# A change to a kernel

A Trainium2 kernel in raw Bass. Each change is traced through the code before it is run; then its result is given, and at the end why.

## The inputs

From the reference program:

~~~python
kernel_name = 'mk_conv_seq_d1_conv_nhwc256_r2_3cfb64'
_drawn_inputs = setup_inputs
def setup_inputs(seed: int=0):
    np.random.seed(seed)
    _w = jnp.asarray
    def _rec_inputs():
        import jax
        import jax.numpy as jnp
        _gk = jax.random.key(seed)
        x = -0.0003929 + 0.9999 * jax.random.normal(jax.random.fold_in(_gk, 1), (16, 32, 32, 128), jnp.float32)
        return x
    x = _rec_inputs()
    def _L0_conv_setup():
        import math
        import jax, jax.numpy as jnp
        import numpy as np
        B, H, W, C = (16, 32, 32, 128)
        _POS = [(-1, -1), (-1, 0), (-1, 1), (0, -1), (0, 0), (0, 1), (1, -1), (1, 0), (1, 1)]
        def _local_attn(hn, w_qkv, b_qkv):
            Bb, Hh, Ww, Cc = hn.shape
            qkv = jnp.einsum('bhwc,dc->bhwd', hn, w_qkv) + b_qkv
            q, k, v = jnp.split(qkv, 3, axis=-1)
            kp = jnp.pad(k, ((0, 0), (1, 1), (1, 1), (0, 0)))
            vp = jnp.pad(v, ((0, 0), (1, 1), (1, 1), (0, 0)))
            scale = 1.0 / math.sqrt(Cc)
            scores = jnp.stack([(q * kp[:, 1 + dy:1 + dy + Hh, 1 + dx:1 + dx + Ww, :]).sum(-1) for dy, dx in _POS], axis=-1) * scale
            w = jax.nn.softmax(scores, axis=-1)
            out = jnp.zeros_like(v)
            for i, (dy, dx) in enumerate(_POS):
                out = out + w[..., i:i + 1] * vp[:, 1 + dy:1 + dy + Hh, 1 + dx:1 + dx + Ww, :]
            return out
        key = jax.random.key(seed)
        ks = jax.random.split(key, 6)
        return {'h': jax.random.normal(ks[0], (B, H, W, C), jnp.float32), 'w_perc': jax.random.normal(ks[1], (3 * C, 1, 3, 3), jnp.float32) * 0.1, 'b_perc': jnp.zeros((3 * C,), jnp.float32), 'w_up1': jax.random.normal(ks[2], (2 * C, 3 * C, 1, 1), jnp.float32) * 0.02, 'b_up1': jnp.zeros((2 * C,), jnp.float32), 'w_up2': jax.random.normal(ks[3], (C, 2 * C, 1, 1), jnp.float32) * 0.02, 'b_up2': jnp.zeros((C,), jnp.float32), 'w_qkv': jax.random.normal(ks[4], (3 * C, C), jnp.float32) * 0.02, 'b_qkv': jnp.zeros((3 * C,), jnp.float32)}
    _L0_conv_all = _L0_conv_setup()
    _L0_conv_in = {k: v for k, v in _L0_conv_all.items() if k in ('w_perc', 'b_perc', 'w_up1', 'b_up1', 'w_up2', 'b_up2', 'w_qkv', 'b_qkv')}
    del _L0_conv_all
    return {'x': x, 'L0_conv_w_perc': _L0_conv_in['w_perc'], 'L0_conv_b_perc': _L0_conv_in['b_perc'], 'L0_conv_w_up1': _L0_conv_in['w_up1'], 'L0_conv_b_up1': _L0_conv_in['b_up1'], 'L0_conv_w_up2': _L0_conv_in['w_up2'], 'L0_conv_b_up2': _L0_conv_in['b_up2'], 'L0_conv_w_qkv': _L0_conv_in['w_qkv'], 'L0_conv_b_qkv': _L0_conv_in['b_qkv']}
def setup_inputs(seed=0):
    import zlib
    import numpy as np
    out = dict(_drawn_inputs(seed))
    spreads = {'L0_conv_b_perc': (0.0, 0.8),
     'L0_conv_b_up1': (0.0, 0.524),
     'L0_conv_b_up2': (0.0, 0.1),
     'L0_conv_b_qkv': (0.0, 0.1)}
    factors = {'L0_conv_w_perc': 3.011, 'L0_conv_w_up1': 2.804}
    for name, (base, spread) in spreads.items():
        noise = np.random.default_rng([zlib.crc32(name.encode()), seed]).standard_normal(out[name].shape)
        drawn = base * np.exp(spread * noise) if base else spread * noise
        out[name] = jnp.asarray(drawn.astype(out[name].dtype))
    for name, factor in factors.items():
        out[name] = (out[name] * factor).astype(out[name].dtype)
    return out
~~~

## The kernel

This version passes the check below. Parts that the changes do not touch are left out, as marked.

~~~python
from contextlib import ExitStack
import numpy as np
import concourse.bass as bass
from concourse import mybir
from concourse.alu_op_type import AluOpType as ALU
ACT = mybir.ActivationFunctionType
AX = mybir.AxisListType
F32 = mybir.dt.float32
F32R = mybir.dt.float32r
BF16 = mybir.dt.bfloat16
P = 128
B, H, W, C = 16, 32, 32, 128
PIX = H * W
TR = P // W
T = H // TR
CH = 512
NCH = PIX // CH
HID = 2 * C
# ... lines 19 to 23 left out
VT = C + 1
# ... lines 25 to 27 left out
WIN = W // K4
S = H * WIN
NJ = 6
ROWW = WIN + 2
PLANE = H * ROWW
M_PLACE = {1: (0, 0), 3: (0, S), 2: (1, 0), 4: (1, S), 0: (2, 0), 5: (2, S)}
M_ORDER = (1, 3, 2, 4, 0, 5)
T_PLACE = {j: i for i, j in enumerate(M_ORDER)}
# ... lines 36 to 59 left out
def build(nc, x_planes, x_rows, w_perc, b_perc, w1_c, b_up1, w2_c, b_up2, wqk_c, wv_c, b_qkv, ident_bf_c,
          mask_c, zero_c, out):
    with ExitStack() as ctx:
        def sb(name, shape, dt=F32):
            return ctx.enter_context(nc.sbuf_tensor(name, shape, dt))
        def sem(name):
            return ctx.enter_context(nc.semaphore(name))
        def psum(name, banks):
            return ctx.enter_context(nc.psum_tensor(name, [P, banks, CH], F32))
        m_ps = psum("m_ps", 3)
        s_ps = psum("s_ps", 2)
        work = psum("work", 3)
# ... lines 72 to 74 left out
        bp = sb("bp", [P, 3])
        b1 = sb("b1", [P, 2])
        b2 = sb("b2", [P, 1])
        bqk = sb("bqk", [P, 2])
        bv = sb("bv", [P, C])
        w1T = sb("w1T", [P, 3, HID])
        w2T = sb("w2T", [P, 2 * C])
        wqk_in = sb("wqk_in", [P, 2, C])
        wv_in = sb("wv_in", [P, C])
        wvT = sb("wvT", [P, VT])
        wqk = sb("wqk", [P, C])
# ... lines 86 to 89 left out
        b1eff = sb("b1eff", [P, 2])
        bq_s = sb("bq_s", [P, 1])
        wg = sb("wg", [P, 3, 3, 3])
        primer = sb("primer", [P, 1])
        whi = sb("whi", [P, NJ, 3, HID], F32R)
        wlo = sb("wlo", [P, NJ, 3, HID], F32R)
# ... lines 96 to 101 left out
        thi = sb("thi", [P, 2, NJ, S], F32R)
        tlo = sb("tlo", [P, 2, NJ, S], F32R)
        m13 = sb("m13", [P, CH])
        ps_sb = sb("ps_sb", [P, CH])
        ru_sb = sb("ru_sb", [P, CH])
# ... lines 107 to 110 left out
        w2hi = sb("w2hi", [P, 2 * C], F32R)
        w2lo = sb("w2lo", [P, 2 * C], F32R)
        h_hi = sb("h_hi", [P, PIX], F32R)
        h_lo = sb("h_lo", [P, PIX], F32R)
        wqk_hi = sb("wqk_hi", [P, C], F32R)
        wqk_lo = sb("wqk_lo", [P, C], F32R)
        h_around = sb("h_around", [P, 2, W + PIX + W])
# ... lines 118 to 142 left out
        acc = [m_ps[:, :, 0:HID], by_row(work_flat[:, 0:3 * HID]), by_row(s_flat[:, 0:3 * HID])]
# ... lines 144 to 151 left out
        biases_in = sem("biases_in")
# ... lines 153 to 156 left out
        zeroed = sem("zeroed")
        wt_ready = sem("wt_ready")
        wt_copied = sem("wt_copied")
        b1_ready = sem("b1_ready")
        b1_done = sem("b1_done")
        z_base_done = sem("z_base_done")
        filters_done = sem("filters_done")
        diag_done = sem("diag_done")
# ... lines 165 to 170 stand in the diff
        whi_done = sem("whi_done")
        wlo_done = sem("wlo_done")
        wlo_dve_done = sem("wlo_dve_done")
        primed = sem("primed")
        bq_wide_done = sem("bq_wide_done")
        consts_done = sem("consts_done")
        m_ready = sem("m_ready")
# ... lines 178 to 182 left out
        thi_done = sem("thi_done")
        m13_done = sem("m13_done")
# ... lines 185 to 190 left out
        ps_done = sem("ps_done")
        ru_done = sem("ru_done")
        y_part_done = sem("y_part_done")
        y_done = sem("y_done")
        h_done = sem("h_done")
        v_done = sem("v_done")
# ... lines 197 to 205 left out
        tlo_done = sem("tlo_done")
# ... lines 207 to 209 left out
        w2hi_done = sem("w2hi_done")
        wa_hi_done = sem("wa_hi_done")
        wa_lo_done = sem("wa_lo_done")
        w2lo_done = sem("w2lo_done")
# ... lines 214 to 219 left out
        def p_blocks(row, tiles=range(T)):
            for dk in range(3):
                shift, near = divmod(row + dk - 1, TR)
                first, end = max(tiles[0], -shift), min(tiles[-1] + 1, T - shift)
# ... lines 224 to 243 left out
        def v_bank(n, part):
            if is_last(n):
                return (m_ps[:, 2, :], work[:, 1, :], m_ps[:, 0, :])[part]
            return work[:, (1, 2, 0)[part], :]
        def o_bank(n, g):
            if isinstance(n, int) and n >= B:
                return ((work[:, 2, :], work[:, 0, :]), (m_ps[:, 1, :], m_ps[:, 2, :]),
                        (work[:, 1, :], m_ps[:, 0, :]))[n - B][g]
# ... lines 252 to 257 stand in the diff
        @block.sync
        def _(sp):
            def load(dst, src, **kw):
                sp.dma_start(dst, src, **kw).then_inc(weights_in, 16)
            def load_planes(n, par):
                sp.dma_start(xp[:, par, :, :, :].rearrange("p k r w -> p (k r w)"), x_planes[n]).then_inc(
                    x_loaded[par], 16)
            def load_rows(n, par):
                sp.dma_start(xr[:, par, :], x_rows[n]).then_inc(xr_loaded[par], 16)
            sp.dma_start(w1T[:, :, :].rearrange("p m d -> p (m d)"), w1_c).then_inc(first_in, 16)
            load_planes(0, 0)
            load(w2T[:, :], w2_c)
            load(wqk_in[:, :, :].rearrange("p j c -> p (j c)"), wqk_c)
# ... lines 271 to 276 stand in the diff
            load_rows(0, 0)
            load_rows(1, 1)
            def store_out(n):
                for g in range(2):
                    sp.wait_ge(o_done, n * 2 - 5 + g)
                    sp.dma_start(out[n - 3][:, g * CH:(g + 1) * CH],
                                 o_sb[:, g * CH:(g + 1) * CH]).then_inc(stored[g], 16)
            def store_late():
                for i, (n, g) in enumerate(LATE):
                    sp.wait_ge(o_done, (B - 3) * 2 + i + 1)
# ... lines 287 to 292 left out
            def body(n, par, conv, attn, store, more):
# ... lines 294 to 297 left out
                if attn and (not isinstance(n, int) or n + 1 < B):
                    sp.wait_ge(h_done, n * 2)
                    load_rows(n + 1, 1 - par)
                if store and from_image(n, 3):
                    store_out(n)
            steady(sp, body, store_late)
            for g in range(2):
                sp.wait_ge(stored[g], 16 * (B + g))
        @block.tensor
        def _(pe):
# ... lines 308 to 317 stand in the diff
                for dy in range(3):
                    pe.wait_ge(diag_done, 3 * dy + 3)
                    for m in range(3):
                        last = pe.matmul(acc[1][:, dy, :], diag[:, m, dy, :], w1T[:, m, :], start=(m == 0),
                                         stop=(m == 2))
                last.then_inc(tap1_done, 1)
            def small_weights():
                pe.wait_ge(weights_in, 16 * N_W)
                wq, wk = wqk_in[:, 0, :], wqk_in[:, 1, :]
                pe.matmul(work[:, 2, P:2 * P], wq, wk, start=True, stop=True)
                pe.matmul(work[:, 2, 2 * P:2 * P + 1], wq, bqk[:, 1:2], start=True, stop=True)
                pe.matmul(work[:, 2, 2 * P + 1:2 * P + 2], wk, bqk[:, 0:1], start=True, stop=True)
                pe.wait_ge(biases_in, 48)
                for g in range(2):
                    for m in range(3):
                        last = pe.matmul(work[:, 2, g:g + 1], w1T[:, m, g * P:(g + 1) * P], bp[:, m:m + 1],
# ... lines 334 to 342 stand in the diff
                b, col = M_PLACE[j]
# ... lines 344 to 365 stand in the diff
                pe.wait_ge(hhi_done, n * 2 - 1)
# ... lines 367 to 372 stand in the diff
                    add(c, w2hi, 0, hid_lo, start=False, stop=False)
                pe.wait_ge(hhi_done, n * 2)
                for c in range(NCH):
                    add(c, w2hi, 1, hid_hi, start=False, stop=False)
                    add(c, w2lo, 1, hid_hi, start=False, stop=False)
                pe.wait_ge(hlo_done, n * 2)
                for c in range(NCH):
                    add(c, w2hi, 1, hid_lo, start=False, stop=True).then_inc(up_ready, 1)
            def project_q(n, hp, c, b):
                cols = slice(W + c * CH, W + (c + 1) * CH)
                pe.matmul(work[:, b, :], wqk[:, :], h_of(n - 1, hp)[:, cols], start=True, stop=True).then_inc(q_ready, 1)
# ... lines 384 to 394 left out
            def project_v(n, hp, part):
                for u, i in enumerate(V_PARTS[part]):
                    last = pe.matmul(v_bank(n, part)[:, u * VT:(u + 1) * VT], h_of(n - 1, hp)[:, W + i * P:W + (i + 1) * P], wvT[:, :],
                                     start=True, stop=True)
                last.then_inc(v_ready, 1)
            def score(n, hp, g):
                s = s_bank(g)[:, :, 0:NEAR]
                for u in range(4):
                    for row in range(TR):
                        q = ((4 * g + u) * TR + row) * W
                        last = pe.matmul(s[row * W:(row + 1) * W, u, :], q_sb[:, q:q + W],
                                         h_of(n - 1, hp)[:, q:q + NEAR], start=True, stop=True,
                                         skip_group_check=True)
                last.then_inc(s_ready, 1)
            def values(n, hp, g):
# ... lines 410 to 416 left out
                for i, first, end in blocks:
                    above = i * TR - 1
                    last = pe.matmul(o_bank(n, g)[:, (first - g * half) * W:(end - g * half) * W], v_of(n - 3, hp)[:, i, :],
# ... lines 420 to 422 left out
            def last_attention():
# ... lines 424 to 458 left out
                pe.wait_ge(v_done, n * 3)
                pe.wait_ge(z_done, n * 4)
                pe.wait_ge(rmax_done, n * 8 - 4)
                for g, fillers in enumerate((5, 3)):
                    for _ in range(fillers):
                        pe.matmul(s_ps[:, 0, 0:S], whi[:, M_ORDER[0], 0, 0:P], thi[:, 0, 0, :], start=True, stop=True)
                    pe.wait_ge(pt_done, (n - 2) * PLACED + 12 + 6 * g)
                    pe.wait_ge(pt_dve_done, 12 + 6 * g)
                    values(n + 2, 1, g)
            def body(n, par, conv, attn, store, more):
                def units(*which):
# ... lines 470 to 484 stand in the diff
                    pe.wait_ge(wa_lo_done, 1)
                    pe.wait_ge(zeroed, 5)
# ... lines 487 to 499 stand in the diff
                    pe.wait_ge(h_done, n * 2)
                    for part in range(3):
                        project_v(n, 1 - par, part)
# ... lines 503 to 528 stand in the diff
                if isinstance(n, int) and n == 0:
                    act.wait_ge(b1_done, 1)
                if from_image(n, 1):
                    act.wait_ge(hlo_done, n * 2 + (half - 1))
                nc.scalar.activation(hid[:, half, :].rearrange("p (r k s) -> p k r s", k=K4, s=WIN),
                                     y[:, half, :, :].rearrange("p k (r s) -> p k r s", s=WIN), ACT.Gelu,
                                     bias=b1eff[:, half:half + 1]).then_inc(hid_done, 1)
            def high_hid(n, half):
                act.wait_ge(hid_done, n * 2 + (half + 1))
                if from_image(n, 1):
                    act.wait_ge(up_ready, n * 2)
                nc.scalar.copy(hid_hi[:, half, :], hid[:, half, :]).then_inc(hhi_done, 1)
            def first_products(i):
                for dy in range(3):
                    nc.scalar.activation(acc[i][:, dy, :], w1T[:, 0, :], ACT.Copy,
                                         scale=wg[:, 0, dy, i:i + 1]).then_inc(first_done, 1)
            def prime_gelu():
                nc.scalar.activation(primer[:, :], w1T[:, 0, 0:1], ACT.Gelu).then_inc(primed, 1)
# ... lines 547 to 554 stand in the diff
            act.wait_ge(ident_in, 16)
            for dy in range(3):
                for m in range(3):
                    nc.scalar.activation(diag[:, m, dy, :], ident_bf[:, :], ACT.Copy,
                                         scale=wg[:, m, dy, 1:2]).then_inc(diag_done, 1)
            act.wait_ge(acc_done, 6)
# ... lines 561 to 581 stand in the diff
            def place_p(n, par, rows):
                if isinstance(n, int) and n == 2:
                    act.wait_ge(zeroed, 5)
                act.wait_ge(ptc_done, n * 2 - 2)
                if from_image(n, 4):
                    act.wait_ge(o_ready, n * 2 - 6)
                for row in rows:
                    place(par, row)
            def exp(n, i):
                act.wait_ge(rmax_done, n * 8 + (i - 7))
                nc.scalar.activation(p_sb[:, i, 0:KEYS], p_sb[:, i, 0:KEYS], ACT.Exp, bias=negmax[:, i:i + 1],
                                     scale=-1.0, accum_out=p_sum[:, i:i + 1]).then_inc(p_done, 1)
            def high_h(n, hp, c):
                act.wait_ge(h_done, n * 2 + (c - 1))
                if from_image(n, 2):
                    act.wait_ge(q_ready, n * 2 - 2)
                nc.scalar.copy(h_hi[:, c * CH:(c + 1) * CH],
                               h_of(n - 1, hp)[:, W + c * CH:W + (c + 1) * CH]).then_inc(h_hi_done, 1)
            def take_q(n, c):
                act.wait_ge(q_ready, n * 2 + (c - 1))
                sums = work[:, 0 if c == 0 else 2, :] if is_last(n) else s_ps[:, c, :]
                nc.scalar.activation(q_sb[:, c * CH:(c + 1) * CH], sums,
                                     ACT.Identity, bias=bq_s[:, :]).then_inc(q_done, 1)
# ... lines 605 to 614 left out
            def last():
# ... lines 616 to 622 left out
                for i in range(T):
                    exp(n, i)
                for g in range(2):
                    act.wait_ge(ptc_done, n * 2 + (g - 1))
                    if g == 0:
                        act.wait_ge(o_ready, n * 2 - 4)
# ... lines 629 to 634 stand in the diff
                    take_m13(n, 0)
# ... lines 636 to 644 stand in the diff
                    for c in range(NCH):
# ... lines 646 to 653 stand in the diff
                if conv:
                    take_m13(n, 1)
# ... lines 656 to 665 stand in the diff
            steady(act, body, last)
        @block.vector
        def _(dve):
            dve.wait_ge(filters_in, 16)
# ... lines 670 to 674 left out
            def transform_ab(n, par):
                d1, d2, d3, d4 = (xp[:, par, k, :, 1:WIN + 1] for k in range(K4))
                dve.wait_ge(x_loaded[par], n * 8 + (8 if par else 16))
                if from_image(n, 1):
                    dve.wait_ge(tlo_done, n * 2)
                nc.vector.scalar_tensor_tensor(out=rows(ab[:, 0, :]), in0=d2, scalar=-4.0, in1=d4, op0=ALU.mult,
                                               op1=ALU.add).then_inc(ab_done, 1)
                nc.vector.scalar_tensor_tensor(out=rows(ab[:, 1, :]), in0=d1, scalar=-4.0, in1=d3, op0=ALU.mult,
                                               op1=ALU.add).then_inc(ab_done, 1)
            def transform(n, par):
                dve.wait_ge(fcge_done, n * 3 + 3)
                f, c, g, e = fc[:, 0, :], fc[:, 1, :], ge[:, 0, :], ge[:, 1, :]
                for j, a, by, b in ((3, f, 2.0, c), (4, f, -2.0, c), (0, g, 4.0, c), (5, f, -4.0, e)):
                    nc.vector.scalar_tensor_tensor(out=t[:, T_PLACE[j], :], in0=a, scalar=by, in1=b, op0=ALU.mult,
                                                   op1=ALU.add).then_inc(td_done, 1)
            def low_t(n, par):
                for i, part in enumerate(T_PARTS):
                    dve.wait_ge(thi_done, n * 2 + (i + 1))
                    nc.vector.tensor_tensor(tlo[:, par, part, :], t[:, part, :], thi[:, par, part, :].bitcast(F32),
                                            ALU.subtract).then_inc(tlo_done, 1)
            def low_h(n, hp):
                for c in range(NCH):
                    cols = slice(c * CH, (c + 1) * CH)
                    dve.wait_ge(h_hi_done, n * 2 + (c - 1))
                    if from_image(n, 2):
                        dve.wait_ge(q_ready, n * 2 - 2)
                    nc.vector.tensor_tensor(h_lo[:, cols], h_of(n - 1, hp)[:, W + c * CH:W + (c + 1) * CH],
                                            h_hi[:, cols].bitcast(F32), ALU.subtract).then_inc(h_lo_done, 1)
            def low_weights(j, k):
                dve.wait_ge(whi_done, k)
                nc.vector.tensor_tensor(wlo[:, j, :, :], weff[j], whi[:, j, :, :].bitcast(F32),
                                        ALU.subtract).then_inc(wlo_dve_done, 1)
            def low_end(j, tap, by, k):
                dve.wait_ge(whi_done, k)
                nc.vector.scalar_tensor_tensor(out=wlo[:, j, :, :], in0=tap, scalar=by,
                                               in1=whi[:, j, :, :].bitcast(F32), op0=ALU.mult,
                                               op1=ALU.subtract).then_inc(wlo_dve_done, 1)
            for k, i in enumerate(TAPS):
                for m in (1, 2):
                    for dy in range(3):
# ... lines 715 to 719 left out
                        nc.vector.scalar_tensor_tensor(out=to[:, dy, :], in0=w1T[:, m, :],
                                                       scalar=wg[:, m, dy, i:i + 1], in1=acc[i][:, dy, :],
                                                       op0=ALU.mult, op1=ALU.add).then_inc(acc_done, 1)
# ... lines 723 to 727 left out
            dve.wait_ge(acc_done, 12)
            nc.vector.tensor_tensor(sum02, tap0, acc[2], ALU.add).then_inc(sums_done, 1)
            dve.wait_ge(tap1_done, 1)
            dve.wait_ge(sums_done, 1)
            nc.vector.tensor_tensor(weff[1], sum02, acc[1], ALU.add).then_inc(weff_done, 1)
# ... lines 733 to 768 stand in the diff
                    dve.wait_ge(hid_done, n * 2 + (half - 1))
                p, s, r, u = ps_sb[:, 0:S], ps_sb[:, S:CH], ru_sb[:, 0:S], ru_sb[:, S:CH]
                dve.wait_ge(ps_done, n * 2 + i)
                nc.vector.tensor_tensor(y[:, half, 0, :], p, s, ALU.add).then_inc(y_part_done, 1)
                nc.vector.scalar_tensor_tensor(out=y[:, half, 2, :], in0=s, scalar=4.0, in1=p, op0=ALU.mult,
                                               op1=ALU.add).then_inc(y_part_done, 1)
                dve.wait_ge(ru_done, n * 2 + i)
                nc.vector.scalar_tensor_tensor(out=y[:, half, 3, :], in0=u, scalar=8.0, in1=r, op0=ALU.mult,
                                               op1=ALU.add).then_inc(y_part_done, 1)
# ... lines 778 to 787 stand in the diff
                first, end = tiles[0], tiles[-1] + 1
                sums = v_bank(n, part)[:, 0:len(tiles) * VT].rearrange("p (t c) -> p t c", c=VT)
                dve.wait_ge(v_ready, n * 3 + (part - 2))
                nc.vector.tensor_tensor(v_of(n - 1, hp)[:, first:end, :], sums[:, :, 0:C],
                                        bv[:, :].unsqueeze(1).to_broadcast([P, len(tiles), C]),
                                        ALU.add).then_inc(v_done, 1)
            def add_zero_keys(n, g):
# ... lines 795 to 805 left out
            def row_max(n, hp, g, part):
                dve.wait_ge(z_done, n * 4 + (2 * g - 2))
                if part is not None:
                    take_v(n, hp, part)
                for u in range(4):
                    i = 4 * g + u
                    nc.vector.tensor_tensor_reduce(out=p_sb[:, i, 0:KEYS], in0=s_bank(g)[:, u, 0:KEYS],
                                                   in1=mask_bf[:, g + u, :], scale=-1.0, scalar=-NEG, op0=ALU.add,
                                                   op1=ALU.min, accum_out=negmax[:, i:i + 1]).then_inc(rmax_done, 1)
            def sums(n, g):
                tiles = slice(4 * g, 4 * g + 4)
                dve.wait_ge(p_done, n * 8 + (4 * g - 4))
                nc.vector.reciprocal(rsum[:, tiles], p_sum[:, tiles]).then_inc(rsum_done, 1)
            def turn_p(n, g):
# ... lines 820 to 838 left out
            def finish_last_y():
                dve.wait_ge(m_ready, B * 6)
                dve.wait_ge(y_part_done, B * 8 - 1)
                sums = m_ps[:, 2, :].rearrange("p (k s) -> p k s", k=2)
                for c in range(NCH):
                    rows = slice(c * S // 2, (c + 1) * S // 2)
                    y03 = y[:, 1, 0:4:3, rows]
                    nc.vector.tensor_tensor(y03, y03, sums[:, :, rows], ALU.add).then_inc(y_done, 1)
            def last():
# ... lines 848 to 882 left out
            def add_last_h():
                n, hp = B + 2, 1
                dve.wait_ge(o_ready, n * 2 - 4)
                for a in range(2):
                    cols = slice(CH + a * CH // 2, CH + (a + 1) * CH // 2)
                    nc.vector.tensor_tensor(o_of(n - 3)[:, cols], o_bank(n, 1)[:, a * CH // 2:(a + 1) * CH // 2],
                                            h_of(n - 3, hp)[:, W + cols.start:W + cols.stop],
                                            ALU.add).then_inc(o_done, 1)
            def sum_h(n, par, parts=range(NCH)):
# ... lines 892 to 894 left out
                for c in parts:
                    cols = slice(c * CH, (c + 1) * CH)
                    dve.wait_ge(up_ready, n * 2 + (c - 1))
                    nc.vector.scalar_tensor_tensor(out=h_of(n - 1, 1 - par)[:, W + c * CH:W + (c + 1) * CH],
# ... lines 899 to 919 stand in the diff
                if attn:
                    low_h(n, 1 - par)
# ... lines 922 to 931 stand in the diff
                if before_last(n):
                    combine_y(n, 1)
                    finish_last_y()
                    sums(n, 1)
                    for g in range(2):
                        turn_p(n, g)
# ... lines 938 to 949 left out
        def _(pool):
# ... lines 951 to 955 left out
            def differences(n, par):
# ... lines 957 to 968 left out
            def sums_ab(n):
                pool.wait_ge(ab_done, n * 2 + 2)
                nc.gpsimd.tensor_tensor(t[:, T_PLACE[1], :], ab[:, 0, :], ab[:, 1, :], ALU.add).then_inc(tp_done, 1)
                nc.gpsimd.tensor_tensor(t[:, T_PLACE[2], :], ab[:, 0, :], ab[:, 1, :],
                                        ALU.subtract).then_inc(tp_done, 1)
            def low_t(n, par, i):
                part = T_PARTS[i]
                pool.wait_ge(thi_done, n * 2 + (i + 1))
                nc.gpsimd.tensor_tensor(tlo[:, par, part, :], t[:, part, :], thi[:, par, part, :].bitcast(F32),
                                        ALU.subtract).then_inc(tlo_done, 1)
            def low_hid(n, half):
                pool.wait_ge(hhi_done, n * 2 + (half + 1))
                if from_image(n, 1):
                    pool.wait_ge(up_ready, n * 2)
                nc.gpsimd.tensor_tensor(hid_lo[:, half, :], hid[:, half, :], hid_hi[:, half, :].bitcast(F32),
                                        ALU.subtract).then_inc(hlo_done, 1)
# ... lines 985 to 990 left out
            differences(0, 0)
            sums_ab(0)
            for i in range(len(T_PARTS)):
                low_t(0, 0, i)
            pool.wait_ge(whi_done, 1)
            pool.wait_ge(end0_done, 1)
# ... lines 997 to 1013 stand in the diff
                        normalise(n, c)
            def last():
                for g in range(2):
                    normalise(B, g)
            steady(pool, body, last)
# ... lines 1019 to 1052 left out
~~~

## The check

Each version is built for the chip and then run in the instruction-level simulator with its race detector on. The run must end, and the outputs must be finite and agree with the reference within bounds. A version can fail by a data race, a semaphore race, a deadlock, NaN or inf, wrong values, a read of memory that it has not written, or a refusal by the build. The simulator fills memory that was never written with NaN and refuses most reads of bytes that still belong to an earlier tile. The race detector takes semaphore waits and drains, with what follows from them, as order. Queue order serves between TensorE's matmuls and transposes, except in the row-tile case below; on another engine it does not order a compute instruction's write after an earlier compute instruction's read, whatever the distance. It also counts as data races, when nothing orders them, two engines on one PSUM bank and 32-partition quadrant, reads included; two matmuls from different row tiles of one tiling mode into one bank and quadrant; and two Pool instructions in which different Q7 cores both read or both write the same 16 partitions, the cores being counted from each operand's start partition. A wait on an engine's compute instruction covers its earlier compute instructions. Most reads of SBUF or PSUM bytes last written under another tensor's name are refused, padding included.

## Change 1, to the kernel above

~~~diff
--- before.py
+++ after.py
@@ -165,6 +165,7 @@
         tap1_done = sem("tap1_done")
         first_done = sem("first_done")
         acc_done = sem("acc_done")
+        warm_done = sem("warm_done")
         sums_done = sem("sums_done")
         weff_done = sem("weff_done")
         end0_done = sem("end0_done")
@@ -252,6 +253,15 @@
             return s_ps[:, g, :]
         def s_bank(g):
             return s_ps[:, g, :].rearrange("p (t k) -> p t k", k=STEP)
+        def is_image(n, i):
+            return isinstance(n, int) and n == i
+        def m_bank(n, half, b):
+            if is_image(n, 0):
+                return ((m_ps[:, 0, :], m_ps[:, 1, :], s_ps[:, 0, :]),
+                        (work[:, 2, :], m_ps[:, 2, :], s_ps[:, 1, :]))[half][b]
+            return m_ps[:, b, :]
+        def m_count(n, half, b):
+            return 2 * b + half + 1 if is_image(n, 0) else n * 6 + (3 * half + b + 1)
         def from_image(n, base):
             return not isinstance(n, int) or n >= base
         block = ctx.enter_context(nc.Block())
@@ -271,6 +281,10 @@
             load(wv_in[:, :], wv_c)
             load(bqk[:, :], b_qkv[0:2 * C].rearrange("(j p) -> p j", p=P), allow_slow_non_contiguous=True)
             load(bv[:, :], b_qkv[2 * C:3 * C].partition_broadcast(P))
+            sp.dma_start(bp[:, :], b_perc.rearrange("(c m) -> c m", m=3)).then_inc(biases_in, 16)
+            sp.dma_start(b1[:, :], b_up1.rearrange("(h p) -> p h", p=P),
+                         allow_slow_non_contiguous=True).then_inc(biases_in, 16)
+            sp.dma_start(b2[:, :], b_up2.rearrange("(p a) -> p a", a=1)).then_inc(biases_in, 16)
             load(mask_bf[:, :, :], mask_c)
             load(zeros[:, :, :], zero_c)
             load_planes(1, 1)
@@ -308,10 +322,6 @@
             def keep_busy(count):
                 for _ in range(count):
                     pe.matmul(work[:, 2, HID + 8:CH], w1T[:, 0, 0:P], w1T[:, 0, 8:HID], start=True, stop=True)
-            def between_units(count):
-                for _ in range(count):
-                    pe.matmul(m_ps[:, 0, S:CH], whi[:, M_ORDER[0], 0, 0:P], thi[:, 0, 0, :], start=True, stop=True,
-                              skip_group_check=True)
             def middle_tap():
                 pe.wait_ge(first_in, 16)
                 keep_busy(5)
@@ -334,9 +344,22 @@
                                          start=(m == 0), stop=(m == 2))
                 last.then_inc(b1_ready, 1)
                 pe.wait_ge(bq_wide_done, 1)
-                keep_busy(5)
                 pe.matmul(work[:, 2, 2 * P + 2:2 * P + 3], bq_wide[:, :], bqk[:, 1:2], start=True,
                           stop=True).then_inc(wt_ready, 1)
+                for _ in range(4):
+                    last = pe.matmul(m_ps[:, 2, S:CH], w1T[:, 0, 0:P], w1T[:, 0, 0:S], start=True, stop=True)
+                last.then_inc(warm_done, 1)
+            def products(n, par, half, j):
+                b, col = M_PLACE[j]
+                bank = m_bank(n, half, b)
+                steps = [(dy, a, c) for dy in (1, 0, 2) for a, c in ((whi, thi), (whi, tlo), (wlo, thi))]
+                for s, (dy, a, c) in enumerate(steps):
+                    first, end = max(0, (1 - dy) * WIN), min(S, S + (1 - dy) * WIN)
+                    by = (dy - 1) * WIN
+                    last = pe.matmul(bank[:, col + first:col + end], a[:, j, dy, half * P:(half + 1) * P],
+                                     c[:, par, T_PLACE[j], first + by:end + by], start=(s == 0),
+                                     stop=(s == len(steps) - 1), skip_group_check=True)
+                return last
             def unit(n, par, i):
                 half, i = divmod(i, NJ)
                 j = M_ORDER[i]
@@ -344,22 +367,37 @@
                 if half == 0 and i in (0, 4):
                     pe.wait_ge(thi_done, n * 2 + (1 if i == 0 else 2))
                     pe.wait_ge(tlo_done, n * 2 + (1 if i == 0 else 2))
-                if col == 0 and (half == 1 or from_image(n, 1)):
+                if col == 0 and half == 0 and is_image(n, 1):
+                    pe.wait_ge((m13_done, ru_done, ru_done)[b], (1, 1, 2)[b])
+                elif col == 0:
                     pe.wait_ge((m13_done, ru_done, y_done)[b], n * 2 + half)
-                if isinstance(n, int) and n == 0 and half == 0:
-                    if j == 0:
-                        pe.wait_ge(wlo_done, 1)
-                    else:
-                        pe.wait_ge(wlo_dve_done, {1: 1, 3: 2, 2: 3, 4: 4, 5: 5}[j])
-                steps = [(dy, a, c) for dy in (1, 0, 2) for a, c in ((whi, thi), (whi, tlo), (wlo, thi))]
-                for s, (dy, a, c) in enumerate(steps):
-                    first, end = max(0, (1 - dy) * WIN), min(S, S + (1 - dy) * WIN)
-                    by = (dy - 1) * WIN
-                    last = pe.matmul(m_ps[:, b, col + first:col + end], a[:, j, dy, half * P:(half + 1) * P],
-                                     c[:, par, T_PLACE[j], first + by:end + by], start=(s == 0),
-                                     stop=(s == len(steps) - 1), skip_group_check=True)
+                last = products(n, par, half, j)
                 if col:
                     last.then_inc(m_ready, 1)
+            def first_image():
+                pe.wait_ge(thi_done, 1)
+                pe.wait_ge(tlo_done, 1)
+                pe.wait_ge(wlo_dve_done, 1)
+                products(0, 0, 0, 1)
+                pe.wait_ge(thi_done, 2)
+                pe.wait_ge(tlo_done, 2)
+                pe.wait_ge(wlo_dve_done, 2)
+                products(0, 0, 0, 5)
+                pe.wait_ge(consts_done, 2)
+                pe.wait_ge(wt_copied, 3)
+                pe.wait_ge(wa_hi_done, 1)
+                pe.wait_ge(b1_done, 1)
+                products(0, 0, 1, 1)
+                products(0, 0, 1, 5)
+                for j, k in ((3, 3), (2, 4), (4, 5)):
+                    pe.wait_ge(wlo_dve_done, k)
+                    for half in range(2):
+                        last = products(0, 0, half, j)
+                        if j != 2:
+                            last.then_inc(m_ready, 1)
+                pe.wait_ge(wlo_done, 1)
+                for half in range(2):
+                    products(0, 0, half, 0).then_inc(m_ready, 1)
             def up(n):
                 def add(c, w, half, h, **kw):
                     return pe.matmul(up_bank(n, c), w[:, half * C:(half + 1) * C], h[:, half, c * CH:(c + 1) * CH], **kw)
@@ -367,6 +405,8 @@
                 pe.wait_ge(hlo_done, n * 2 - 1)
                 if from_image(n, 2):
                     pe.wait_ge(z_done, n * 4 - 4)
+                if is_image(n, 2):
+                    pe.wait_ge(v_done, 3)
                 for c in range(NCH):
                     add(c, w2hi, 0, hid_hi, start=True, stop=False)
                     add(c, w2lo, 0, hid_hi, start=False, stop=False)
@@ -470,15 +510,13 @@
                     if conv:
                         for i in which:
                             unit(n, par, i)
-                if isinstance(n, int) and n == 0:
+                if is_image(n, 0):
                     middle_tap()
                     small_weights()
-                    units(0)
-                    between_units(12)
-                    units(1, 4, 2, 3)
-                else:
-                    units(0, 1, 2, 3)
-                if isinstance(n, int) and n == 1:
+                    first_image()
+                    return
+                units(0, 1, 2, 3)
+                if is_image(n, 1):
                     pe.wait_ge(wt_copied, 3)
                     pe.wait_ge(w2hi_done, 1)
                     pe.wait_ge(w2lo_done, 1)
@@ -487,13 +525,15 @@
                 if attn and from_image(n, 3):
                     for g in range(2):
                         values(n, 1 - par, g)
-                if isinstance(n, int) and n == 0:
-                    units(5)
+                units(4, 5)
+                if is_image(n, 1):
+                    units(6, 7, 8)
+                    up(n)
+                    units(9, 10, 11)
                 else:
-                    units(4, 5)
-                if attn:
-                    up(n)
-                units(6, 7, 8)
+                    if attn:
+                        up(n)
+                    units(6, 7, 8)
                 if attn:
                     for c in range(NCH):
                         project_q_parts(n, c)
@@ -503,26 +543,23 @@
                     for g in range(2):
                         pe.wait_ge(q_done, n * 2 + (g - 1))
                         score(n, 1 - par, g)
-                units(9, 10, 11)
+                if not is_image(n, 1):
+                    units(9, 10, 11)
             steady(pe, body, last_attention)
         @block.scalar
         def _(act):
             act.dma_start(wp[:, :, :, :], w_perc.rearrange("(c m) a y x -> c m (a y) x", m=3)).then_inc(filters_in, 16)
             act.dma_start(ident_bf[:, :], ident_bf_c).then_inc(ident_in, 16)
-            act.dma_start(bp[:, :], b_perc.rearrange("(c m) -> c m", m=3)).then_inc(biases_in, 16)
-            act.dma_start(b1[:, :], b_up1.rearrange("(h p) -> p h", p=P),
-                          allow_slow_non_contiguous=True).then_inc(biases_in, 16)
-            act.dma_start(b2[:, :], b_up2.rearrange("(p a) -> p a", a=1)).then_inc(biases_in, 16)
             def high_t(n, par):
                 act.wait_ge(td_done, n * 4 + 4)
                 act.wait_ge(tp_done, n * 2 + 2)
                 for part in T_PARTS:
                     nc.scalar.copy(thi[:, par, part, :], t[:, part, :]).then_inc(thi_done, 1)
             def take_m13(n, half):
-                act.wait_ge(m_ready, n * 6 + (3 * half + 1))
+                act.wait_ge(m_ready, m_count(n, half, 0))
                 if half or from_image(n, 1):
                     act.wait_ge(ru_done, n * 2 + half)
-                nc.scalar.copy(m13[:, :], m_ps[:, 0, :]).then_inc(m13_done, 1)
+                nc.scalar.copy(m13[:, :], m_bank(n, half, 0)).then_inc(m13_done, 1)
             def gelu(n, half):
                 act.wait_ge(y_part_done, n * 8 + (4 * half + 4))
                 act.wait_ge(y_done, n * 2 + (half + 1))
@@ -547,8 +584,9 @@
             def prime_exp():
                 act.wait_ge(primed, B + 1)
                 nc.scalar.activation(primer[:, :], w1T[:, 0, 0:1], ACT.Exp).then_inc(primed, 1)
+            act.wait_ge(zeroed, 1)
+            nc.scalar.activation(primer[:, :], h_around[:, 0, 0:1], ACT.Gelu).then_inc(primed, 1)
             act.wait_ge(first_in, 16)
-            prime_gelu()
             act.wait_ge(filters_done, 1)
             for i in TAPS:
                 first_products(i)
@@ -561,21 +599,24 @@
             nc.scalar.mul(whi[:, 0, :, :], tap0, -1.5).then_inc(whi_done, 1)
             nc.scalar.mul(end0, tap0, -1.5).then_inc(end0_done, 1)
             high_t(0, 0)
-            for i, j in enumerate((1, 3, 2, 4)):
-                act.wait_ge(weff_done, i + 1)
+            def high_weights(k, j):
+                act.wait_ge(weff_done, k)
                 nc.scalar.copy(whi[:, j, :, :], weff[j]).then_inc(whi_done, 1)
-                if j == 3:
-                    nc.scalar.mul(whi[:, 5, :, :], acc[2], -6.0).then_inc(whi_done, 1)
+            high_weights(1, 1)
+            act.wait_ge(sums_done, 2)
+            nc.scalar.mul(whi[:, 5, :, :], acc[2], -6.0).then_inc(whi_done, 1)
             act.wait_ge(wt_ready, 1)
             act.wait_ge(b1_ready, 1)
             wa = work[:, 2, :]
-            nc.scalar.copy(wvT[:, 0:C], wv_in[:, :]).then_inc(wt_copied, 1)
-            nc.scalar.copy(w2hi[:, :], w2T[:, :]).then_inc(w2hi_done, 1)
             nc.scalar.mul(wqk[:, :], wa[:, C:2 * C], SCALE).then_inc(wt_copied, 1)
             nc.scalar.mul(wvT[:, C:VT], wa[:, 2 * C:2 * C + 1], -SCALE).then_inc(wt_copied, 1)
             nc.scalar.mul(wqk_hi[:, :], wa[:, C:2 * C], SCALE).then_inc(wa_hi_done, 1)
             nc.scalar.mul(bq_s[:, :], wa[:, 2 * C + 1:2 * C + 2], SCALE).then_inc(consts_done, 1)
             nc.scalar.mul(bqk_s[:, :], wa[:, 2 * C + 2:2 * C + 3], -SCALE).then_inc(consts_done, 1)
+            nc.scalar.copy(wvT[:, 0:C], wv_in[:, :]).then_inc(wt_copied, 1)
+            for k, j in ((2, 3), (3, 2), (4, 4)):
+                high_weights(k, j)
+            nc.scalar.copy(w2hi[:, :], w2T[:, :]).then_inc(w2hi_done, 1)
             def place(hp, row, tiles=range(T)):
                 for rows, there, cols, to_rows, to_there, to_cols in p_blocks(row, tiles):
                     nc.scalar.copy(pt[to_rows, hp, to_there, to_cols], ptc[rows, there, cols]).then_inc(pt_done, 1)
@@ -629,6 +670,48 @@
                     for row in (0, 1):
                         place(1, row, range(4 * g, 4 * g + 4))
             def body(n, par, conv, attn, store, more):
+                if is_image(n, 0):
+                    take_m13(0, 0)
+                    high_t(1, 1)
+                    take_m13(0, 1)
+                    gelu(0, 0)
+                    high_hid(0, 0)
+                    prime_gelu()
+                    return
+                if is_image(n, 1):
+                    take_m13(1, 0)
+                    gelu(0, 1)
+                    high_hid(0, 1)
+                    take_m13(1, 1)
+                    for c in range(NCH):
+                        high_h(1, 0, c)
+                    for c in range(NCH):
+                        take_q(1, c)
+                    high_t(2, 0)
+                    gelu(1, 0)
+                    high_hid(1, 0)
+                    gelu(1, 1)
+                    for i in range(T):
+                        exp(1, i)
+                    prime_gelu()
+                    return
+                if is_image(n, 2):
+                    high_hid(1, 1)
+                    take_m13(2, 0)
+                    place_p(2, 0, (0, 1, 2))
+                    for c in range(NCH):
+                        high_h(2, 1, c)
+                    place_p(2, 0, (3,))
+                    for c in range(NCH):
+                        take_q(2, c)
+                    high_t(3, 1)
+                    gelu(2, 0)
+                    take_m13(2, 1)
+                    high_hid(2, 0)
+                    for i in range(T):
+                        exp(2, i)
+                    prime_gelu()
+                    return
                 if attn:
                     gelu(n - 1, 1)
                 if conv:
@@ -636,9 +719,7 @@
                 if attn:
                     high_hid(n - 1, 1)
                 if store:
-                    place_p(n, par, (0, 1))
-                if store:
-                    place_p(n, par, (2, 3))
+                    place_p(n, par, (0, 1, 2, 3))
                 if more:
                     high_t(n + 1, 1 - par)
                 if attn:
@@ -646,8 +727,6 @@
                         high_h(n, 1 - par, c)
                 if conv:
                     gelu(n, 0)
-                if isinstance(n, int) and n == 1:
-                    act.wait_ge(consts_done, 2)
                 if attn:
                     for c in range(NCH):
                         take_q(n, c)
@@ -656,10 +735,7 @@
                 if more:
                     high_hid(n, 0)
                 if attn:
-                    for i in range(4):
-                        exp(n, i)
-                if attn:
-                    for i in range(4, T):
+                    for i in range(T):
                         exp(n, i)
                 if conv:
                     prime_gelu()
@@ -733,36 +809,34 @@
             nc.vector.scalar_tensor_tensor(out=mix02, in0=tap0, scalar=0.25, in1=acc[2], op0=ALU.mult,
                                            op1=ALU.add).then_inc(sums_done, 1)
             low_weights(1, 2)
+            low_end(5, acc[2], -6.0, 3)
+            dve.wait_ge(biases_in, 48)
+            dve.wait_ge(consts_done, 2)
+            dve.wait_ge(wt_copied, 2)
+            dve.wait_ge(wa_hi_done, 1)
+            nc.vector.tensor_tensor(b1eff[:, :], work[:, 2, 0:2], b1[:, :], ALU.add).then_inc(b1_done, 1)
             dve.wait_ge(sums_done, 2)
+            dve.wait_ge(warm_done, 1)
             nc.vector.scalar_tensor_tensor(out=weff[3], in0=acc[1], scalar=-0.5, in1=mix02, op0=ALU.mult,
                                            op1=ALU.subtract).then_inc(weff_done, 1)
             nc.vector.tensor_tensor(weff[2], sum02, acc[1], ALU.subtract).then_inc(weff_done, 1)
-            low_weights(3, 3)
             dve.wait_ge(weff_done, 3)
             nc.vector.scalar_tensor_tensor(out=weff[4], in0=acc[1], scalar=0.5, in1=mix02, op0=ALU.mult,
                                            op1=ALU.subtract).then_inc(weff_done, 1)
+            low_weights(3, 4)
             low_weights(2, 5)
             low_weights(4, 6)
-            low_end(5, acc[2], -6.0, 4)
-            dve.wait_ge(biases_in, 48)
-            dve.wait_ge(w2hi_done, 1)
-            nc.vector.tensor_tensor(w2lo[:, :], w2T[:, :], w2hi[:, :].bitcast(F32), ALU.subtract).then_inc(w2lo_done, 1)
-            dve.wait_ge(consts_done, 2)
-            dve.wait_ge(wt_copied, 3)
-            dve.wait_ge(wa_hi_done, 1)
-            nc.vector.tensor_tensor(wqk_lo[:, :], wqk[:, :], wqk_hi[:, :].bitcast(F32), ALU.subtract).then_inc(wa_lo_done, 1)
-            nc.vector.tensor_tensor(b1eff[:, :], work[:, 2, 0:2], b1[:, :], ALU.add).then_inc(b1_done, 1)
             nc.vector.tensor_scalar(z_base[:, :, :], zeros[:, :, :], bqk_s[:, 0:1], None,
                                     ALU.add).then_inc(z_base_done, 1)
             dve.wait_ge(z_base_done, 1)
             def combine(n, half):
                 i = half + 1
                 dve.wait_ge(m13_done, n * 2 + i)
-                dve.wait_ge(m_ready, n * 6 + (3 * half + 2))
+                dve.wait_ge(m_ready, m_count(n, half, 1))
                 if half or from_image(n, 1):
                     dve.wait_ge(y_part_done, n * 8 + 4 * half)
-                nc.vector.tensor_tensor(ps_sb[:, :], m13[:, :], m_ps[:, 1, :], ALU.add).then_inc(ps_done, 1)
-                nc.vector.tensor_tensor(ru_sb[:, :], m13[:, :], m_ps[:, 1, :], ALU.subtract).then_inc(ru_done, 1)
+                nc.vector.tensor_tensor(ps_sb[:, :], m13[:, :], m_bank(n, half, 1), ALU.add).then_inc(ps_done, 1)
+                nc.vector.tensor_tensor(ru_sb[:, :], m13[:, :], m_bank(n, half, 1), ALU.subtract).then_inc(ru_done, 1)
             def combine_y(n, half):
                 i = half + 1
                 if from_image(n, 1):
@@ -778,10 +852,10 @@
                 nc.vector.scalar_tensor_tensor(out=y[:, half, 1, :], in0=u, scalar=2.0, in1=r, op0=ALU.mult,
                                                op1=ALU.add).then_inc(y_part_done, 1)
             def finish_y(n, half):
-                dve.wait_ge(m_ready, n * 6 + (3 * half + 3))
+                dve.wait_ge(m_ready, m_count(n, half, 2))
                 dve.wait_ge(y_part_done, n * 8 + (4 * half + 3))
                 y03 = y[:, half, 0:4:3, :]
-                nc.vector.tensor_tensor(y03, y03, m_ps[:, 2, :].rearrange("p (k s) -> p k s", k=2),
+                nc.vector.tensor_tensor(y03, y03, m_bank(n, half, 2).rearrange("p (k s) -> p k s", k=2),
                                         ALU.add).then_inc(y_done, 1)
             def take_v(n, hp, part):
                 tiles = V_PARTS[part]
@@ -899,21 +973,70 @@
                                                    in0=up_bank(n, c), scalar=b2[:, 0:1],
                                                    in1=xr[:, 1 - par, cols], op0=ALU.add,
                                                    op1=ALU.add).then_inc(h_done, 1)
+            def softmax_front(n, par):
+                take_v(n, 1 - par, 0)
+                for g in range(2):
+                    add_zero_keys(n, g)
+                    row_max(n, 1 - par, g, g + 1)
             def body(n, par, conv, attn, store, more):
+                if is_image(n, 0):
+                    transform_ab(1, 1)
+                    transform(1, 1)
+                    combine(0, 0)
+                    low_t(1, 1)
+                    combine_y(0, 0)
+                    finish_y(0, 0)
+                    combine(0, 1)
+                    combine_y(0, 1)
+                    finish_y(0, 1)
+                    return
+                if is_image(n, 1):
+                    combine(1, 0)
+                    combine_y(1, 0)
+                    transform_ab(2, 0)
+                    finish_y(1, 0)
+                    sum_h(1, 1)
+                    low_h(1, 0)
+                    transform(2, 0)
+                    combine(1, 1)
+                    low_t(2, 0)
+                    combine_y(1, 1)
+                    finish_y(1, 1)
+                    softmax_front(1, 1)
+                    for g in range(2):
+                        sums(1, g)
+                        turn_p(1, g)
+                    return
+                if is_image(n, 2):
+                    transform_ab(3, 1)
+                    combine(2, 0)
+                    sum_h(2, 0)
+                    low_h(2, 1)
+                    transform(3, 1)
+                    combine_y(2, 0)
+                    finish_y(2, 0)
+                    low_t(3, 1)
+                    softmax_front(2, 0)
+                    combine(2, 1)
+                    sums(2, 0)
+                    combine_y(2, 1)
+                    finish_y(2, 1)
+                    turn_p(2, 0)
+                    sums(2, 1)
+                    turn_p(2, 1)
+                    return
                 if more:
                     transform_ab(n + 1, 1 - par)
                 if conv:
                     combine(n, 0)
-                if attn and from_image(n, 3):
+                if attn:
                     for g in range(2):
                         add_h(n, 1 - par, g)
                 if more:
                     transform(n + 1, 1 - par)
-                if not from_image(n, 3) and attn:
-                    sum_h(n, par)
                 if conv:
                     combine_y(n, 0)
-                if from_image(n, 3) and attn:
+                if attn:
                     sum_h(n, par)
                 if conv:
                     finish_y(n, 0)
@@ -922,10 +1045,7 @@
                 if more:
                     low_t(n + 1, 1 - par)
                 if attn:
-                    take_v(n, 1 - par, 0)
-                    for g in range(2):
-                        add_zero_keys(n, g)
-                        row_max(n, 1 - par, g, g + 1)
+                    softmax_front(n, par)
                     sums(n, 0)
                 if conv:
                     combine(n, 1)
@@ -997,17 +1117,31 @@
             nc.gpsimd.tensor_tensor(wlo[:, 0, :, :], end0, whi[:, 0, :, :].bitcast(F32),
                                     ALU.subtract).then_inc(wlo_done, 1)
             differences(1, 1)
+            pool.wait_ge(w2hi_done, 1)
+            nc.gpsimd.tensor_tensor(w2lo[:, :], w2T[:, :], w2hi[:, :].bitcast(F32), ALU.subtract).then_inc(w2lo_done, 1)
+            pool.wait_ge(wt_copied, 1)
+            pool.wait_ge(wa_hi_done, 1)
+            nc.gpsimd.tensor_tensor(wqk_lo[:, :], wqk[:, :], wqk_hi[:, :].bitcast(F32),
+                                    ALU.subtract).then_inc(wa_lo_done, 1)
             def body(n, par, conv, attn, store, more):
-                if more:
-                    sums_ab(n + 1)
-                if attn:
-                    low_hid(n - 1, 1)
+                if is_image(n, 0):
+                    sums_ab(1)
+                    differences(2, 0)
+                    pool.wait_ge(y_part_done, 8)
+                    low_hid(0, 0)
+                    return
+                if is_image(n, 1):
+                    low_hid(0, 1)
+                    sums_ab(2)
+                else:
+                    if more:
+                        sums_ab(n + 1)
+                    if attn:
+                        low_hid(n - 1, 1)
                 if conv and (not isinstance(n, int) or n + 2 < B):
                     pool.wait_ge(tlo_done, n * 2 + 4)
                     differences(n + 2, par)
                 if more:
-                    if not from_image(n, 1):
-                        pool.wait_ge(y_done, n * 2 + 2)
                     low_hid(n, 0)
                 for c in range(NCH):
                     if attn:
~~~

### Trace

1. Hunks in order, without judgement.
 - New semaphore `warm_done`.
 - `is_image`, `m_bank` and `m_count`: image 0 gets six banks. Half 0 uses m_ps 0, m_ps 1, s_ps 0; half 1 uses work 2, m_ps 2, s_ps 1.
 - The `bp`, `b1`, `b2` loads move from the ACT queue to SP, still on `biases_in`.
 - PE: `between_units` goes. Four warm matmuls write `m_ps[:, 2, S:CH]`. `products` and `first_image` are new. Image 1's unit waits and order change. `up(2)` also waits for `v_done` 3.
 - ACT: the primer reads `h_around`; `wt_copied` is reordered; images 0 to 2 get their own bodies; the `consts_done` wait in the body goes.
 - DVE: `low_end(5)` and `b1eff` move earlier, `w2lo` and `wqk_lo` leave, and images 0 to 2 get their own bodies.
 - Pool: takes `w2lo` and `wqk_lo`; image 0 loses its `tlo_done` 4 wait before `differences(2, 0)` and its `y_done` wait.

2. `m_ready` for image 0. The increments come from j=3 (1, 2), j=4 (3, 4) and j=0 (5, 6). `2 * b + half + 1` gives 1/2, 3/4, 5/6. Bank 0 holds j=1,3; bank 1 holds j=2,4; bank 2 holds j=5,0. In each, the incrementing group is the second. The total of 6 matches `n * 6` for image 1. Each `start=True` clears bits only after the bank's other group has finished, so no partial sum is lost.

3. Do the image 0 banks still hold weights?
 - s_ps 0 and s_ps 1 hold `acc[2]`. Its readers are `sum02`, `mix02`, ACT's `mul(whi[:, 5...])` and `low_end`. `low_end` waits for `whi_done` 3 (whi0, whi1, whi5). `products(0, 0, 0, 5)` waits for `wlo_dve_done` 2, which is `low_end` itself.
 - Work 2 holds `wa` and the bias sums. PE waits for `consts_done` 2, `wt_copied` 3, `wa_hi_done` 1 and `b1_done` 1, so every reader is done.
 - ACT and DVE both read work 2. `b1eff` first waits for `wt_copied` 2, `wa_hi_done` 1 and `consts_done` 2. In the new order those two `wt_copied` counts are the two copies that read `wa`.

4. Warm matmuls: could they meet `acc[0][:, 2, :]` in m_ps bank 2? They follow `pe.wait_ge(bq_wide_done, 1)`. The instruction that raises it is not printed. No printed ACT line does. If it sits in the lines after DVE's tap loop, the wait covers all `acc[0]` reads. No printed line shows a conflict. Later, half 1's bank 1 starts over with `start=True`.

5. Weight counts. `whi_done`: j=0,1,5,3,2,4 give 1 to 6, matching the DVE arguments 2, 3, 4, 5, 6. `wlo_dve_done`: 1, 5, 3, 2, 4 give 1 to 5, matching `first_image`. `weff_done` order is 1, 3, 2, 4, matching `high_weights`. DVE stops for `warm_done` and `consts_done`; both need only PE's small weights and ACT work that precedes `high_weights(2, 3)`. No cycle.

6. Pool's weights. `w2lo` waits for `w2hi_done`; `wqk_lo` waits for `wt_copied` 1 (now `wqk`) and `wa_hi_done`. The operands are SBUF tensors, legal for Pool. ACT's `w2T` read follows `wt_ready`, and PE raised that after `weights_in`; Pool inherits it.

7. Removed ACT `consts_done` wait: is `bq_s` read unordered on its own engine? `take_q(1)` waits for `q_ready`. PE issued that after `first_image` waited for `consts_done` 2, so the chain orders the read.

8. Primer: `act.wait_ge(zeroed, 1)` then a read of `h_around[:, 0, 0:1]`. The Pool memsets are left out, so which one raises count 1 cannot be seen. `primed` still reaches B + 1: one at the start and one per convolving body.

9. Image 0 run. ACT: `take_m13(0,0)` at 1, `high_t(1,1)` (td 8, tp 4), `take_m13(0,1)` at 2 with `ru_done` 1, `gelu(0,0)`. DVE: transforms of 1, `combine(0,0)` at 3, `low_t(1,1)`, `finish_y(0,0)` at 5, half 1 at 4 and 6. Pool's `sums_ab(1)` needs `ab_done` 4, which DVE raises first. `fcge_done` 6 comes from the preamble and also covers Pool's earlier `wlo` read of `end0`. All of it advances.

10. Pool's `differences(2, 0)` without `tlo_done` 4. DVE's `transform(1, 1)` reads `fc` and `ge`; does anything hold Pool back? `sums_ab(1)` waits for `ab_done` 4, which precedes `transform(1, 1)`. The removed wait did order it. The body of `differences` is left out, and so is its own list of waits; a `td_done` wait there would close this. The printed lines neither close it nor prove the race. It is the main open point.

11. Image 1 on PE. Half 0 needs m_ps 0 (read by `take_m13(0,0)`, `m13_done` 1), m_ps 1 (`combine(0,0)`, `ru_done` 1) and m_ps 2 (`combine(0,1)`, `ru_done` 2). The tuple `(1, 1, 2)` is exact. s_ps is next used by the q products, after unit 10's `y_done` 3. Work 2 is free once `high_hid(0,0)`, behind `take_m13(0,1)`, raises `hhi_done` 1.

12. Image 1 progress. Units 6 to 8 need `m13_done` 3 and `ru_done` 3, both before `up`. `up(1)` needs hhi 2 and hlo 2: ACT `high_hid(0,1)`, then Pool `low_hid(0,1)`. DVE `sum_h`, `low_h`, `transform(2,0)`, then `combine(1,1)` at `m_ready` 11 from unit 9. `low_t(2,0)` needs thi 5, raised after `take_q`. No cycle. `gelu(1,1)` waits for `y_done` 4, raised before `softmax_front`.

13. Image 2 progress. `up(2)` needs hhi 4 (ACT's first instruction), hlo 4 (Pool after `ab_done` 8, DVE's first work) and `v_done` 3 from image 1. `take_m13(2,1)` needs 16 (unit 7), `combine(2,1)` 17 (unit 9), `finish_y(2,1)` 18 (unit 11, after unit 10's `y_done` 5). `high_hid(2,0)` precedes the exps that `sums(2,0)` needs. `gelu(2,1)` falls to the generic body of image 3.

14. Weighing. Counts, banks and progress agree everywhere printed. The riskiest new access is image 0 taking banks s_ps 0/1 and work 2, closed by `wlo_dve_done` 2 and `b1_done`/`consts_done`. The open possibility, ranked first, is a data race on `fc`/`ge` from step 10; after it the primer's source. Neither is shown by a printed line, so a pass is forecast with moderate confidence.

Verdict before the run: it passes the check (chance of passing: 62 in 100).

### Result

The version passed the check.

## Why change 1 passed

A near version failed with a data race:

~~~text
PsumBankConflict: PSUM bank conflict (core 0): Activation READ(s_ps) and the earlier DVE READ(s_ps) both use PSUM bank 3, partitions 0-31, and nothing orders them: the earlier instruction is DVE instruction #23 and engine Activation is only synchronized with DVE instructions through #22.
[cut]
~~~

From that version to this one:

~~~diff
--- before.py
+++ after.py
@@ -406,4 +406,6 @@
                 if from_image(n, 2):
                     pe.wait_ge(z_done, n * 4 - 4)
+                if is_image(n, 2):
+                    pe.wait_ge(v_done, 3)
                 for c in range(NCH):
                     add(c, w2hi, 0, hid_hi, start=True, stop=False)
@@ -602,5 +604,5 @@
                 nc.scalar.copy(whi[:, j, :, :], weff[j]).then_inc(whi_done, 1)
             high_weights(1, 1)
-            act.wait_ge(acc_done, 12)
+            act.wait_ge(sums_done, 2)
             nc.scalar.mul(whi[:, 5, :, :], acc[2], -6.0).then_inc(whi_done, 1)
             act.wait_ge(wt_ready, 1)
~~~

The place most easily broken is ACT's early read of `acc[2]`, in s_ps. The diff moves `nc.scalar.mul(whi[:, 5, :, :], acc[2], -6.0)` up to directly after `high_weights(1, 1)`. That call waits only for `weff_done` 1, the `weff[1]` write; DVE's next instruction, `mix02`, also reads `acc[2]`. The near version's `act.wait_ge(acc_done, 12)` adds nothing, since it covers only earlier DVE work. Its message says ACT is synchronized through DVE #22 while #23 reads s_ps; the last DVE instruction that ACT has waited for is `weff[1]`, so that is #22, and `mix02`, the next one, is #23. `act.wait_ge(sums_done, 2)` waits for `mix02` itself. The other direction holds too: `low_end(5, acc[2], -6.0, 3)` waits for this copy.

In the passing kernel the same copy followed the `weff_done` 2 wait; `weff[3]` comes after `mix02`.

The rule is in the check, the message and the Trainium skill's PSUM page: two engines on one bank and quadrant need order, two reads included.

The other added line, `pe.wait_ge(v_done, 3)`, guards a later place. Image 1 runs `softmax_front` after `finish_y(1, 1)`, so `y_done` no longer covers `take_v`, and `z_done` 4 precedes the last `take_v`. `up_bank` is not printed, and no shown run isolates this line.

On a chip. No chip run of this version is shown, and a pass in the simulator leaves that open.

The trace in hindsight. Step 3 decided most of the case: it names `sum02`, `mix02`, the ACT `mul` and `low_end` as readers of `acc[2]`, but orders them only against PE, apart from `low_end`, which its `whi_done` 3 wait puts after the ACT `mul`. It never asks what orders the ACT `mul` against `mix02`, and no step cites `sums_done` 2. Step 13 counts `v_done` 3 without saying what it guards. Steps 4, 8 and 10 leave doubts on unprinted lines (`bq_wide_done`, the `zeroed` memsets, the waits in `differences`); the pass settles all three for the checker. Step 9's claim that `fcge_done` 6 "also covers Pool's earlier `wlo` read of `end0`" rests on the left-out body of `differences` and the unprinted place of `end0`.

To carry over. When a read of a PSUM bank is moved earlier on one engine, check that its wait covers each access of that bank and quadrant by every other engine, reads included, that is not itself behind a wait for the moved read; a count that covers only the writers is too small where such a read remains, as `mix02` did here.
